# A change to a kernel

A Trainium2 kernel in raw Bass. Each change is traced through the code before it is run; then its result is given, and at the end why.

## The inputs

From the reference program:

~~~python
kernel_name = 'mk_gnn_preln_d4_gnn_r8_9b9afd'
~~~

The reference program's inputs, by name, type and shape:

~~~text
x: float32 [1250, 512]
src: int32 [20000]
dst: int32 [20000]
L0_gnn_W_l: float32 [512, 512]
L0_gnn_b_l: float32 [512]
L0_gnn_W_r: float32 [512, 512]
L0_gnn_gamma: float32 [512]
L0_gnn_beta: float32 [512]
L1_gnn_norm1_g: float32 [512]
L1_gnn_norm1_b: float32 [512]
L1_gnn_norm2_g: float32 [512]
L1_gnn_norm2_b: float32 [512]
L1_gnn_W_conv: float32 [512, 512]
L1_gnn_b_conv: float32 [512]
L1_gnn_Wq: float32 [512, 512]
L1_gnn_Wk: float32 [512, 512]
L1_gnn_Wv: float32 [512, 512]
L1_gnn_Wo: float32 [512, 512]
L1_gnn_proj: float32 [256, 64]
L2_gnn_Ws: float32 [8, 512, 64]
L2_gnn_Wb: float32 [8, 64]
L2_gnn_a_w: float32 [8, 128]
L2_gnn_a_b: float32 [8]
L3_gnn_W: float32 [512, 1536]
~~~

## The kernel

This version passes the check below. Parts that the changes do not touch are left out, as marked.

~~~python
from contextlib import ExitStack
import concourse.bass as bass
from concourse import mybir
ALU = mybir.AluOpType
ACT = mybir.ActivationFunctionType
AX = mybir.AxisListType.X
F32, BF16, F16 = mybir.dt.float32, mybir.dt.bfloat16, mybir.dt.float16
I32, I16 = mybir.dt.int32, mybir.dt.int16
RMAX = bass.bass_isa.ReduceOp.max
N, E, D = 1250, 20000, 512
TILES, ROWS = 10, 125
KD = D // 128
CHUNK = 125
PAIRS = E // (2 * CHUNK)
H, DH = 8, 64
VA = DH + 1
NPERF, MPERF = 256, 256
PB = NPERF // 128
EPS, KEPS = 1e-5, 1e-6
NEG = -1e30
CAP = 1e30
LEAD = 3
MAX_STEPS3 = ((), (), (0,), (1, 2), (3,), (4, 5), (6,), (7,), (8, 9), ())
HS = 2048.0
EXACT16 = 2048.0
TINY = 1e-30
HEAD_HALF = 5
SIZE = {F32: 4, I32: 4, BF16: 2, F16: 2, I16: 2}
def wide_matmul(pe, ps, rows, lhsT, rhs, start, stop):
    for lo, hi in ((0, 512), (512, 1024), (1024, N)):
        mm = pe.matmul(ps[0:rows, lo:hi], lhsT, rhs[:, lo:hi], start=start, stop=stop, skip_group_check=True)
    return mm
def block_at(ps, rows, t):
    at = 512 * (t // 4) + ROWS * (t % 4)
    return ps[0:rows, at:at + ROWS]
def blocks_out(copy, dst, ps, rows):
    banks = ps[0:rows, :].rearrange("p (b c) -> p b c", b=3)
    copy(dst[:, 0:1000].rearrange("p (b c) -> p b c", b=2), banks[:, 0:2, 0:500])
    return copy(dst[:, 1000:N], banks[:, 2, 0:250])
def gnn_program(nc, a, out, layers=4):
    ctx = ExitStack()
    with ctx:
        def sb(name, shape, dt=F32):
            return ctx.enter_context(nc.sbuf_tensor(name, shape, dt))
        def sem(name):
            return ctx.enter_context(nc.semaphore(name))
        x_nm = sb("x_nm", [128, TILES, D])
        cnt = sb("cnt", [128, TILES, N], I16)
        cntT = sb("cntT", [128, TILES, N], I16)
        ident = sb("ident", [128, 128])
        ident_bf = sb("ident_bf", [128, 128], BF16)
        sel = sb("sel", [3 * TILES, TILES, 128], BF16)
# ... lines 53 to 55 left out
        zero_bf = sb("zero_bf", [1, 512], BF16)
        deg_col = sb("deg_col", [128, TILES])
        row_sb = sb("row_sb", [3 * TILES, 2, ROWS], BF16)
        bn6 = sb("bn6", [128, TILES, 6])
# ... lines 60 to 62 left out
        vec = sb("vec", [128, 8, KD])
# ... lines 64 to 94 left out
        AW = 31584
        arena = sb("arena", [128, AW])
        def region(off, shape, dt=F32):
            n = 1
            for s in shape:
                n *= s
            words = (n * SIZE[dt] + 3) // 4
            assert off + words <= AW, (off, words)
            v = arena[:, off:off + words]
            if dt != F32:
                v = v.bitcast(dt)
            if len(shape) == 2:
                v = v.rearrange("p (a b) -> p a b", a=shape[0])
            if len(shape) == 3:
                v = v.rearrange("p (a b c) -> p a b c", a=shape[0], b=shape[1])
            return v
# ... lines 111 to 114 left out
        h_pair = [region(2560 * i, [TILES, D], F16) for i in range(2)]
        h32 = [region(12620 + 512 * i, [D]) for i in range(2)]
        G = 13644
        hot_src = [region(G + 625 * i, [N], BF16) for i in range(2)]
        hot_dst = [region(G + 1250 + 64 * i, [128], BF16) for i in range(2)]
        cnt_f = [region(G + 1400 + 1250 * i, [N]) for i in range(2)]
        iota_h = region(G + 3900, [N], F16)
        e_raw = region(G + 4530, [2, 2 * CHUNK], I32)
        e_f = region(G + 5030, [2, 2 * CHUNK])
        e_col = region(G + 5530, [2, PAIRS, 2])
        pair_mm = region(G + 5900, [2])
        pair_row = arena[0:1, G + 6000:G + 6160]
        tile_lo = arena[0:1, G + 6160:G + 6170]
        up_row = arena[0:1, G + 6200:G + 6280]
        down_row = arena[0:1, G + 6280:G + 6360]
        flag = [arena[0:1, G + 6400 + 800 * i:G + 7200 + 800 * i].rearrange("p (t q) -> p t q", t=TILES)
                for i in range(2)]
        bnd = arena[0:1, G + 8000:G + 8080].rearrange("p (r t) -> p r t", r=8)
        aggT = region(G, [KD, N])
        yT = region(G + 5000, [KD, N])
        w_nat = [region(G + 5000 + 2048 * i, [KD, D]) for i in range(2)]
        w_a = region(G + 10300, [KD, D])
        w_b = region(G + 12348, [KD, D])
        cntT_16 = [region(G + 14400 + 625 * i, [N], F16) for i in range(2)]
# ... lines 139 to 171 left out
        psW = [ctx.enter_context(nc.psum_tensor(f"wide{i}", [128, 1536], F32)) for i in range(2)]
        small = ctx.enter_context(nc.psum_tensor("small", [128, 1024], F32))
        psS = [small[:, 0:512], small[:, 512:1024]]
        def acc_view(ps):
            return ps[0:ROWS, 0:1024].rearrange("p (u c) -> p u c", u=2)[:, :, 0:HEAD_HALF * VA].rearrange(
                "p u (t d) -> p u t d", d=VA)
        names = """x_in edges_in vec_in w_in edges_f32 edges_turned edge_cols pair_bounds bounds_turned bounds_row
            pair_cols bounds_set consts_set hot0_made hot1_made hot0_free hot1_free tile_counted counts_f32
            counts_i16 counts_turning counts_turn_read deg_split deg_turned deg_row_out deg_wide deg_rows
            ln_ready h_made h_turned hT_made x_plus_h h1_made h_split cT_wide cT_used lo_wide lo_made lo_used agg_full agg_read w_turned w_turn_read y_full y_out
# ... lines 182 to 188 left out
        S = {n: sem(n) for n in names}
        block = ctx.enter_context(nc.Block())
        class Order:
            def __init__(self, eng, semaphore):
                self.eng, self.sem, self.base, self.n = eng, semaphore, 0, 0
            def __call__(self, ins):
                self.n += 1
                ins.then_inc(self.sem, 1)
                self.eng.wait_ge(self.sem, self.base + self.n)
        def phase_end(eng, n):
            eng.drain().then_inc(S["phase_done"], 1)
            eng.wait_ge(S["phase_done"], 5 * n)
        def s0_use(h, t):
            return TILES // 2 + (TILES + 1) * h + t + 2
        def s1_use(h, t):
            return TILES * h - TILES // 2 + t + 1
        def split_cols(eng, done, dst, rest, src):
            part = [dst[:, i, :] if len(dst.shape) == 3 else dst[:, :, i, :] for i in range(3)]
            done(eng.tensor_copy(part[0], src))
            done(eng.tensor_tensor(rest, src, part[0], ALU.subtract))
            done(eng.tensor_copy(part[1], rest))
            return eng.tensor_tensor(part[2], rest, part[1], ALU.subtract)
        def h_tiles(l):
            return TILES * min(l, 2) + KD * max(l - 2, 0)
        def has_big_count(eng):
            return eng.value_load(bounds_i[0:1, 3 * TILES:3 * TILES + 1], min_val=0, max_val=1)
        @block.sync
        def _(sp):
            col = "(k p) -> p k"
            sp.dma_start(e_raw[0:PAIRS, 0, :], a["dst"].rearrange("(p e) -> p e", p=PAIRS)).then_inc(S["edges_in"], 16)
            sp.dma_start(e_raw[0:PAIRS, 1, :], a["src"].rearrange("(p e) -> p e", p=PAIRS)).then_inc(S["edges_in"], 16)
            for t in range(0, TILES, 5):
                sp.dma_start(x_nm[0:ROWS, t:t + 5, :], a["x"].rearrange("(t p) f -> p t f", p=ROWS)[:, t:t + 5, :]).then_inc(S["x_in"], 16)
            with nc.allow_non_contiguous_dma(reason="feature vectors as columns, 4 bytes a partition"):
                for i, name in enumerate(["L0_gnn_b_l", "L0_gnn_gamma", "L0_gnn_beta", "L1_gnn_norm1_g",
                                          "L1_gnn_norm1_b", "L1_gnn_norm2_g", "L1_gnn_norm2_b", "L1_gnn_b_conv"]):
                    sp.dma_start(vec[:, i, :], a[name].rearrange(col, p=128)).then_inc(S["vec_in"], 16)
            for r in range(2):
                sp.dma_start(proj_nat[:, :, DH * r:DH * r + DH],
                             a["L1_gnn_proj"].rearrange("(b m) d -> m b d", m=128)).then_inc(S["vec_in"], 16)
            rows = "(k p) n -> p k n"
            phase_end(sp, 1)
            sp.dma_start(w_nat[0], a["L0_gnn_W_l"].rearrange(rows, p=128)).then_inc(S["w_in"], 16)
            sp.dma_start(w_nat[1], a["L0_gnn_W_r"].rearrange(rows, p=128)).then_inc(S["w_in"], 16)
            phase_end(sp, 2)
            sp.dma_start(w_a, a["L1_gnn_Wq"].rearrange(rows, p=128)).then_inc(S["w_in"], 16)
            sp.dma_start(w_b, a["L1_gnn_Wk"].rearrange(rows, p=128)).then_inc(S["w_in"], 16)
            sp.dma_start(wv, a["L1_gnn_Wv"].rearrange(rows, p=128)).then_inc(S["w_in"], 16)
            sp.dma_start(wo, a["L1_gnn_Wo"].rearrange(rows, p=128)).then_inc(S["w_in"], 16)
            phase_end(sp, 3)
            sp.dma_start(w_a, a["L1_gnn_W_conv"].rearrange(rows, p=128)).then_inc(S["w_in"], 16)
            phase_end(sp, 4)
            for k in range(KD):
                sp.dma_start(w_gat[:, k, :, :], a["L2_gnn_Ws"][:, 128 * k:128 * k + 128, :].rearrange("h p d -> p h d")).then_inc(S["w_in"], 16)
            sp.dma_start(wb_row, a["L2_gnn_Wb"].rearrange("h d -> (h d)").partition_broadcast(128)).then_inc(S["w_in"], 16)
            sp.dma_start(a_rows.rearrange("p h d -> p (h d)"), a["L2_gnn_a_w"].rearrange("h d -> (h d)").partition_broadcast(128)).then_inc(S["w_in"], 16)
            sp.dma_start(ab_row, a["L2_gnn_a_b"].partition_broadcast(128)).then_inc(S["w_in"], 16)
            phase_end(sp, 5)
            phase_end(sp, 6)
            w3 = a["L3_gnn_W"].rearrange(rows, p=128)
            sp.dma_start(w_k, w3[:, :, D:2 * D]).then_inc(S["w_in"], 16)
            sp.dma_start(w_q, w3[:, :, 0:D]).then_inc(S["w_in"], 16)
            sp.dma_start(w_v, w3[:, :, 2 * D:3 * D]).then_inc(S["w_in"], 16)
            phase_end(sp, 7)
            def stack(b, g):
                own = slice(DH * b, DH * b + DH)
                for dst, (top, low) in ((q12, (q_part[0], q_part[1])), (k11, (k_part[0], k_part[0])), (k22, (k_part[1], k_part[1])),
                                        (q13, (q_part[0], q_part[2])), (k31, (k_part[2], k_part[0]))):
                    sp.dma_start(dst[b][0:DH, :], top[own, g, :]).then_inc(S[f"stack{b}_set"], 16)
                    sp.dma_start(dst[b][DH:128, :], low[own, g, :]).then_inc(S[f"stack{b}_set"], 16)
            if layers >= 4:
                stack(0, 0)
                stack(1, 0)
                with sp.Fori(0, H // 2 - 1) as g:
                    for b in range(2):
                        sp.wait_ge(S["s0_full"], s0_use(2 * g + b, TILES - 1))
                        stack(b, g + 1)
            phase_end(sp, 8)
            sp.dma_start(out.rearrange("(t p) f -> p t f", p=ROWS), x_nm[0:ROWS, :, :]).then_inc(S["stored"], 16)
            sp.wait_ge(S["stored"], 16)
        @block.gpsimd
        def _(pool):
            done = Order(pool, S["pool_done"])
            pool.memset(ident[:, :], 1.0)
            pool.memset(sel[:, :, :], 0.0)
            pool.memset(half_c[:, :], 0.5)
            done(pool.memset(zero_bf[:, :], 0.0))
            done(pool.affine_select(out=ident[:, :], in_=ident[:, :], compare_op=ALU.is_equal, fill=0.0, base=0,
                                    pattern=[[-1, 128]], channel_multiplier=1))
            for r in range(3):
                done(pool.affine_select(out=sel[:, :, :], in_=sel[:, :, :], compare_op=ALU.not_equal, fill=1.0, base=-r * TILES,
                                        pattern=[[-1, TILES], [0, 128]], channel_multiplier=1))
            pool.tensor_copy(ident_bf[:, :], ident[:, :])
            many = dict(allow_small_or_imprecise_dtypes=True, channel_multiplier=0)
            done(pool.iota(tile_lo, pattern=[[ROWS, TILES]], base=0, **many))
            done(pool.iota(up_row, pattern=[[1, PAIRS]], base=1, **many))
            done(pool.iota(down_row, pattern=[[-1, PAIRS]], base=PAIRS, **many))
            pool.iota(iota_h[:, :], pattern=[[1, N]], base=0, **many).then_inc(S["consts_set"], 1)
            for t in range(TILES):
                pool.wait_ge(S["counts_f32"], t + 1)
                pool.tensor_copy(cnt[0:ROWS, t, :], cnt_f[t % 2][0:ROWS, :]).then_inc(S["counts_i16"], 1)
            phase_end(pool, 1)
            for t in range(TILES):
                pool.wait_ge(S["h_made"], t + 1)
                pool.tensor_tensor(x_nm[0:ROWS, t, :], x_nm[0:ROWS, t, :], h32[t % 2][0:ROWS, :], ALU.add).then_inc(S["x_plus_h"], 1)
            phase_end(pool, 2)
            pool.wait_ge(S["uk_max"], H)
# ... lines 296 to 308 left out
            def target_terms(h):
                pool.wait_ge(S["maxed"], TILES * (h + 1))
                z, z02 = zcol[0:ROWS, 0, :], zcol[0:ROWS, 1, :]
                done(pool.tensor_tensor(z, mcol[0:ROWS, h % 2, :], tcol[0:ROWS, h, :], ALU.add))
                done(pool.tensor_scalar(z02, z, 0.2, None, ALU.mult))
                done(pool.tensor_scalar(z, z, 0.0, 0.8, ALU.max, ALU.mult))
                done(pool.tensor_tensor(z, z, z02, ALU.add))
                pool.tensor_tensor(ucol[0:ROWS, 0, :], tcol[0:ROWS, h, :], z, ALU.subtract)
                done(pool.tensor_tensor(ucol[0:ROWS, 1, :], t02[0:ROWS, h, :], z, ALU.subtract))
                split_cols(pool, done, parts[0:ROWS, :, :, :], split_rest[0:ROWS, 0:2, :], ucol[0:ROWS, :, :]).then_inc(S["uw_cols"], 1)
# ... lines 319 to 326 left out
            def maxima_split(h):
                pool.wait_ge(S["m_made"], h + 1)
                done(pool.tensor_scalar(zcol[0:ROWS, 0, :], mcol[0:ROWS, 0, :], -1.0, None, ALU.mult))
                split_cols(pool, done, parts[0:ROWS, 0, :, :], split_rest[0:ROWS, 0, :], zcol[0:ROWS, 0, :]).then_inc(S["m_split"], 1)
# ... lines 331 to 335 left out
        def _(act):
            def copy(dst, src, **k):
                return act.activation(dst, src, ACT.Copy, **k)
            for t in range(TILES + 1):
                if t < TILES:
                    act.wait_ge(S["tile_counted"], t + 1)
                    if t >= 2:
                        act.wait_ge(S["counts_i16"], t - 1)
                        act.wait_ge(S["counts_turning"], 3 * (t - 1))
                    copy(cnt_f[t % 2][0:ROWS, :], psW[t % 2][0:ROWS, 0:N], accum_out=deg_col[0:ROWS, t:t + 1]).then_inc(S["counts_f32"], 1)
                if t >= 1:
                    for r, (lo, hi) in enumerate(((0, 4), (4, 8), (8, 10))):
                        n = 3 * (t - 1) + r
                        act.wait_ge(S["counts_turning"], n + 1)
                        src = psS[n % 2][0:ROWS, 0:(hi - lo) * ROWS].rearrange("p (b c) -> p b c", b=hi - lo)
                        copy(cntT[0:ROWS, lo:hi, (t - 1) * ROWS:t * ROWS], src).then_inc(S["counts_turn_read"], 1)
            act.wait_ge(S["deg_turned"], 1)
            copy(row_sb[:, 0, :], psS[1][0:3 * TILES, 0:ROWS]).then_inc(S["deg_row_out"], 1)
            roots = [0]
            def take_root(rows, cols):
                roots[0] += 1
                act.wait_ge(S["var_ready"], roots[0])
                act.activation(root[0:rows, 0:cols], var_eps[0:rows, 0:cols], ACT.Sqrt).then_inc(S["root_out"], 1)
            def upper_part(l, t):
                act.wait_ge(S["h_made"], TILES * l + t + 1)
                act.mul(h_pair[0][0:ROWS, t, :], h32[t % 2][0:ROWS, :], HS).then_inc(S["h1_made"], 1)
            def relu_norm(l):
                take_root(ROWS, TILES)
                act.wait_ge(S["ln_ready"], l + 1)
                for t in range(TILES):
                    if l < 2 and t >= 2:
                        act.wait_ge(S["h_turned"], h_tiles(l) + t - 1)
                        act.wait_ge(S["h_split"], TILES * l + t - 1)
                        if l == 0:
                            act.wait_ge(S["x_plus_h"], t - 1)
                    dst = h32[t % 2][0:ROWS, :] if l < 2 else h_nm[0:ROWS, t, :]
                    act.activation(dst, x_nm[0:ROWS, t, :], ACT.Relu, bias=nbias[0:ROWS, t:t + 1],
                                   scale=rstd[0:ROWS, t:t + 1]).then_inc(S["h_made"], 1)
                    if l < 2 and t >= 1:
                        upper_part(l, t - 1)
                if l < 2:
                    upper_part(l, TILES - 1)
            def widen(l, big):
                for half in range(2):
                    for j in range(TILES):
                        n = TILES * (2 * l + half) + j
                        if j >= 2:
                            act.wait_ge(S["cT_used"], n - 1)
                        elif n >= TILES:
                            act.wait_ge(S["agg_full"], 2 * l + half)
                        copy(cntT_16[j % 2][0:ROWS, :], cntT[0:ROWS, j, :]).then_inc(S["cT_wide"], 1)
                    with act.If(big > 0):
                        for j in range(TILES):
                            n = TILES * (2 * l + half) + j
                            if j >= 2:
                                act.wait_ge(S["lo_used"], n - 1)
                            else:
                                act.wait_ge(S["cT_used"], TILES * (2 * l + half) + TILES - 1 + j)
                            copy(cntT_16[j % 2][0:ROWS, :], cntT[0:ROWS, j, :]).then_inc(S["lo_wide"], 1)
            phase_end(act, 1)
            big = has_big_count(act)
            relu_norm(0)
            for n in range(2 * KD):
                act.wait_ge(S["w_turned"], n + 1)
                w = (w_a, w_b)[n // KD]
                copy(w[:, n % KD, :], psS[n % 2][:, :]).then_inc(S["w_turn_read"], 1)
            widen(0, big)
            for f in range(KD):
                act.wait_ge(S["y_full"], f + 1)
                act.activation(yT[:, f, :], psW[f % 2][:, 0:N], ACT.Identity, bias=bl_c[:, f:f + 1]).then_inc(S["y_out"], 1)
            take_root(128, KD)
# ... lines 407 to 410 left out
            if layers >= 2:
# ... lines 412 to 416 left out
                act.wait_ge(S["proj_turned"], 1)
                copy(projT[:, :], psW[1][:, 1024:1024 + MPERF]).then_inc(S["proj_out"], 1)
                act.wait_ge(S["kbias_set"], 1)
                for h in range(H):
# ... lines 421 to 453 left out
                def b_row_in(h):
                    act.wait_ge(S["b_turned"], h + 1)
                    copy(row_sb[:, 0, :], psS[1][0:3 * TILES, 0:ROWS]).then_inc(S["b_rows"], 1)
                def b_out(h, b):
                    act.wait_ge(S["b_wide"], h + 1)
                    blocks_out(copy, b_row[b][0:ROWS, :], psW[0], ROWS).then_inc(S["b_out"], 1)
                def uw_row_in(h):
                    act.wait_ge(S["uw_turned"], h + 1)
                    copy(row_sb[:, :, :].rearrange("p r c -> p (r c)"), psS[1][0:3 * TILES, 0:2 * ROWS]).then_inc(S["uw_rows"], 1)
                def uw_out(h, b, r):
                    act.wait_ge(S["uw_wide"], 2 * h + r + 1)
                    blocks_out(copy, (u_row, w_row)[r][b][0:ROWS, :], psW[0], ROWS).then_inc(S["uw_out"], 1)
# ... lines 466 to 495 left out
            if layers >= 4:
                relu_norm(3)
                for n in range(2 * KD):
# ... lines 499 to 501 left out
                    act.wait_ge(S["proj3_rest"], n + 1)
                    copy(part[1][:, n % KD, :], psW[n % 2][:, 0:N]).then_inc(S["proj3_2"], 1)
                phase_end(act, 7)
                def head(h):
                    act.wait_ge(S["s0_full"], s0_use(h, -1))
                    copy(row_sb[:, 0, :], psW[0][0:3 * TILES, 0:ROWS]).then_inc(S["s0_free"], 1)
                    for t in range(TILES):
                        act.wait_ge(S["s0_full"], s0_use(h, t))
                        act.wait_ge(S["prob_made"], H * TILES + h * TILES + t - 1)
                        act.activation(ex3[t % 2][0:ROWS, :], psW[0][0:ROWS, 0:N], ACT.Exp).then_inc(S["s0_free"], 1)
# ... lines 512 to 517 left out
        def _(dve):
            done = Order(dve, S["dve_done"])
            tt, ts, stt = dve.tensor_tensor, dve.tensor_scalar, dve.scalar_tensor_tensor
            def take_wait():
                dve.sem_inc(S["waits_taken"], 1)
            dve.wait_ge(S["edges_in"], 32)
            dve.tensor_copy(e_f[0:PAIRS, :, :], e_raw[0:PAIRS, :, :]).then_inc(S["edges_f32"], 1)
            dve.wait_ge(S["edges_f32"], 1)
            dve.tensor_reduce(pair_mm[0:PAIRS, 0:1], e_f[0:PAIRS, 0, :], AX, ALU.max)
            dve.tensor_reduce(pair_mm[0:PAIRS, 1:2], e_f[0:PAIRS, 0, :], AX, ALU.min).then_inc(S["pair_bounds"], 1)
            dve.wait_ge(S["edges_turned"], 1)
            src = psS[0][0:ROWS, 0:4 * PAIRS].rearrange("e (s g p) -> e s p g", s=2, g=2)
            for s in range(2):
                c = dve.tensor_copy(e_col[0:ROWS, s, :, :], src[:, s, :, :])
            c.then_inc(S["edge_cols"], 1)
            dve.wait_ge(S["bounds_turned"], 1)
            dve.wait_ge(S["consts_set"], 1)
            done(dve.tensor_copy(pair_row, psS[1][0:1, 0:2 * PAIRS]))
            shape = [1, TILES, PAIRS]
# ... lines 537 to 559 left out
            c.then_inc(S["bounds_set"], 1)
            dve.wait_ge(S["bounds_set"], 1)
            for g in range(2):
                dve.sem_inc(S[f"hot{g}_free"], 1)
            for t in range(TILES):
                first, start, end = (dve.value_load(bounds_i[0:1, i * TILES + t:i * TILES + t + 1], min_val=m,
                                                    max_val=TILES * PAIRS - (1 - m) if i else PAIRS - 1)
                                     for i, m in ((0, 0), (1, 0), (2, 1)))
                with dve.Fori(start, end) as n:
                    k = nc.s_assert_within(n - start + first, 0, PAIRS - 1,
                                           skip_runtime_bounds_check_because="first + (end - start) <= PAIRS by construction")
                    for g in range(2):
                        dve.wait_ge(S[f"hot{g}_free"], n + 1)
                        ts(hot_src[g][0:ROWS, :], iota_h[0:ROWS, :], e_col[0:ROWS, 1, k, g:g + 1], None, ALU.is_equal)
                        ts(hot_dst[g][0:ROWS, 0:ROWS], iota_h[0:ROWS, t * ROWS:(t + 1) * ROWS],
                           e_col[0:ROWS, 0, k, g:g + 1], None, ALU.is_equal).then_inc(S[f"hot{g}_made"], 1)
            roots = [0]
            def rsqrt(dst, var):
                rows, cols = dst.shape
                ts(var_eps[0:rows, 0:cols], var, EPS, None, ALU.add).then_inc(S["var_ready"], 1)
                roots[0] += 1
                dve.wait_ge(S["root_out"], roots[0])
                done(dve.reciprocal(dst, root[0:rows, 0:cols]))
            def ln_stats(l):
                if l == 0:
                    dve.wait_ge(S["x_in"], 32)
                for t in range(TILES):
                    s = dve.bn_stats(bn6[0:ROWS, t, :], x_nm[0:ROWS, t, :])
                done(s)
                for t in range(TILES):
                    s = dve.bn_aggr(mv[0:ROWS, t, :], bn6[0:ROWS, t, :])
                done(s)
                rsqrt(rstd[0:ROWS, :], mv[0:ROWS, :, 1])
                stt(nbias[0:ROWS, :], mv[0:ROWS, :, 0], -1.0, rstd[0:ROWS, :], ALU.mult, ALU.mult).then_inc(S["ln_ready"], 1)
                if l < 2:
                    for t in range(TILES):
                        dve.wait_ge(S["h_turned"], h_tiles(l) + t + 1)
                        dve.tensor_copy(hT[:, :, t * ROWS:(t + 1) * ROWS], psS[t % 2][:, 0:KD * ROWS].rearrange("p (k c) -> p k c", k=KD)).then_inc(S["hT_made"], 1)
                        dve.wait_ge(S["h1_made"], TILES * l + t + 1)
                        stt(h_pair[1][0:ROWS, t, :], h32[t % 2][0:ROWS, :], HS, h_pair[0][0:ROWS, t, :], ALU.mult, ALU.subtract).then_inc(S["h_split"], 1)
                    return
                for k in range(KD):
                    dve.wait_ge(S["h_turned"], h_tiles(l) + k + 1)
                    blocks_out(dve.tensor_copy, hT[:, k, :], psW[k % 2], 128).then_inc(S["hT_made"], 1)
            def low_counts(l, half, big):
                with dve.If(big > 0):
                    for j in range(TILES):
                        dve.wait_ge(S["lo_wide"], TILES * (2 * l + half) + j + 1)
                        tt(cntT_16[j % 2][0:ROWS, :], cntT[0:ROWS, j, :], cntT_16[j % 2][0:ROWS, :], ALU.subtract).then_inc(S["lo_made"], 1)
            def bn_over_nodes(src, ready, gamma, beta, s_out, b_out):
                for f in range(KD):
# ... lines 611 to 621 left out
            def add_back(base):
                for t in range(TILES):
                    dve.wait_ge(S["z_turned"], base + t + 1)
                    tt(x_nm[0:ROWS, t, :], x_nm[0:ROWS, t, :], psS[t % 2][0:ROWS, :], ALU.add).then_inc(S["x_updated"], 1)
            def sums(h, b, layer, ps):
                dve.wait_ge(S["prob_used"], (layer * H + h + 1) * TILES)
                acc = acc_view(ps)
                rd = rden[0:ROWS, b, :]
                rd2 = rd.rearrange("p (u t) -> p u t", u=2)
                done(ts(rd2, acc[:, :, :, DH], TINY, None, ALU.max))
                done(dve.reciprocal(rd, rd))
                done(tt(head_sum[0:ROWS, :, :, :], acc[:, :, :, 0:DH], rd2.unsqueeze(3).to_broadcast([ROWS, 2, HEAD_HALF, DH]), ALU.mult))
                xs = x_nm[0:ROWS, :, :].rearrange("p t (h d) -> p t h d", h=H)[:, :, h, :]
                tt(xs, xs, head_sum[0:ROWS, :, :, :].rearrange("p u t d -> p (u t) d"), ALU.add).then_inc(S["acc_read"], 1)
# ... lines 636 to 662 left out
                bn_over_nodes(hT, lambda f: dve.wait_ge(S["hT_made"], h_tiles(2)), g1_c, b1_c, scl1, shf1).then_inc(S["bn1_ready"], 1)
# ... lines 664 to 719 left out
            if layers >= 3:
# ... lines 721 to 737 left out
                def largest(h, b, k):
                    if not (isinstance(h, int) and h == 0 and k < 2):
                        dve.wait_ge(S["maxed"], h * TILES + k - 1)
                    take_wait()
                    dve.tensor_tensor_reduce(junk[0:ROWS, k % 2, :], b_row[b][0:ROWS, :], mask[0:ROWS, k, :], 1.0, 2 * NEG,
                                             ALU.add, ALU.max, mcol[0:ROWS, b, k:k + 1]).then_inc(S["maxed"], 1)
                def make_prob(n, k, ordered=True):
                    dve.wait_ge(S["ex_made"], n + 1)
                    if ordered:
                        dve.wait_ge(S["prob_used"], n - 1)
                    stt(prob[k % 2][0:ROWS, :], ex2[k % 2][0:ROWS, :], CAP, cntT[0:ROWS, k, :],
                        ALU.min, ALU.mult).then_inc(S["prob_made"], 1)
# ... lines 750 to 766 left out
                SUM_STEPS = 3
# ... lines 768 to 789 left out
            if layers >= 4:
# ... lines 791 to 803 left out
                def maximum(t, i, use):
                    dve.wait_ge(S[f"s{i}_full"], use)
                    take_wait()
                    return dve.tensor_tensor_reduce(psW[i][0:ROWS, 0:N], psW[i][0:ROWS, 0:N], mask3[0:ROWS, t, :], 1.0, 2 * NEG,
                                                    ALU.add, ALU.max, mcol[0:ROWS, 0, t:t + 1])
# ... lines 809 to 823 left out
                for t in range(TILES):
                    maximum(t, t % 2, t // 2 + 1).then_inc(S[f"s{t % 2}_free"], 1)
                dve.drain().then_inc(S["m_made"], 1)
                head3(0, True, None)
# ... lines 828 to 839 left out
        def _(pe):
            def turn(dst, src, k):
                return pe.transpose(dst, src, ident[0:k, 0:k])
            def turn_parts(ps, src):
                return pe.matmul(ps[0:3 * TILES, 0:ROWS], src.rearrange("p r t -> p (r t)"), ident_bf[0:ROWS, 0:ROWS], start=True, stop=True)
            pe.wait_ge(S["consts_set"], 1)
            pe.wait_ge(S["edges_f32"], 1)
            for s in range(2):
                for g in range(2):
                    at = (2 * s + g) * PAIRS
                    m = turn(psS[0][0:CHUNK, at:at + PAIRS], e_f[0:PAIRS, s, g * CHUNK:(g + 1) * CHUNK], PAIRS)
            m.then_inc(S["edges_turned"], 1)
            pe.wait_ge(S["pair_bounds"], 1)
            for r in range(2):
                m = turn(psS[1][0:1, r * PAIRS:(r + 1) * PAIRS], pair_mm[0:PAIRS, r:r + 1], PAIRS)
            m.then_inc(S["bounds_turned"], 1)
            pe.wait_ge(S["bounds_set"], 1)
            def turn_counts(t):
                pe.wait_ge(S["counts_f32"], t + 1)
                for r, (lo, hi) in enumerate(((0, 4), (4, 8), (8, 10))):
                    n = 3 * t + r
                    if n >= 2:
                        pe.wait_ge(S["counts_turn_read"], n - 1)
                    if n == 2:
                        pe.wait_ge(S["edge_cols"], 1)
                    for j in range(lo, hi):
                        m = turn(psS[n % 2][0:ROWS, (j - lo) * ROWS:(j - lo + 1) * ROWS], cnt_f[t % 2][0:ROWS, j * ROWS:(j + 1) * ROWS], ROWS)
                    m.then_inc(S["counts_turning"], 1)
            def zero_matmul(ps, start, stop):
                for lo, hi in ((0, 512), (512, 1024), (1024, N)):
                    mm = pe.matmul(ps[0:ROWS, lo:hi], zero_bf[:, 0:ROWS], zero_bf[:, 0:hi - lo], start=start, stop=stop)
                return mm
            for t in range(TILES):
# ... lines 873 to 876 left out
                if t == 0:
                    pe.wait_ge(S["edge_cols"], 1)
                zero_matmul(psW[t % 2], True, False)
                with pe.Fori(start, end) as n:
                    for g in range(2):
                        pe.wait_ge(S[f"hot{g}_made"], n + 1)
                        wide_matmul(pe, psW[t % 2], ROWS, hot_dst[g][0:ROWS, 0:ROWS], hot_src[g][0:ROWS, :], False, False).then_inc(S[f"hot{g}_free"], 1)
                zero_matmul(psW[t % 2], False, True).then_inc(S["tile_counted"], 1)
                if t >= 1:
                    turn_counts(t - 1)
            turn_counts(TILES - 1)
            pe.wait_ge(S["counts_turn_read"], 3 * TILES)
            pe.wait_ge(S["deg_split"], 1)
            turn_parts(psS[1], parts[0:ROWS, 0, :, :]).then_inc(S["deg_turned"], 1)
            pe.wait_ge(S["deg_row_out"], 1)
            def spread(ps, row, signal):
                for t in range(TILES):
                    m = pe.matmul(block_at(ps, 128, t), sel[:, t, :], row, start=True, stop=True)
                m.then_inc(signal, 1)
            spread(psW[0], row_sb[:, 0, :], S["deg_wide"])
            phase_end(pe, 1)
            def turn_h(l):
                if l < 2:
                    for t in range(TILES):
                        pe.wait_ge(S["h_made"], TILES * l + t + 1)
                        if t >= 2:
                            pe.wait_ge(S["hT_made"], h_tiles(l) + t - 1)
                        for k in range(KD):
                            m = turn(psS[t % 2][:, k * ROWS:(k + 1) * ROWS], h32[t % 2][0:ROWS, 128 * k:128 * k + 128], ROWS)
                        m.then_inc(S["h_turned"], 1)
                    return
                for k in range(KD):
                    if k >= 2:
                        pe.wait_ge(S["hT_made"], h_tiles(l) + k - 1)
                    for t in range(TILES):
                        if k == 0:
                            pe.wait_ge(S["h_made"], TILES * l + t + 1)
                        m = turn(block_at(psW[k % 2], 128, t), h_nm[0:ROWS, t, 128 * k:128 * k + 128], ROWS)
                    m.then_inc(S["h_turned"], 1)
            def zero_all(ps, start, stop):
                for lo, hi in ((0, 512), (512, 1024), (1024, N)):
                    mm = pe.matmul(ps[:, lo:hi], zero_bf[:, 0:128], zero_bf[:, 0:hi - lo], start=start, stop=stop, skip_group_check=True)
                return mm
            def aggregate(l, big):
                def tile(half, j, start):
                    for kk in range(2):
                        k = 2 * half + kk
                        for part in h_pair:
                            m = wide_matmul(pe, psW[kk], 128, part[0:ROWS, j, 128 * k:128 * k + 128], cntT_16[j % 2][0:ROWS, :],
                                            start and part is h_pair[0], False)
                    return m
                pe.wait_ge(S["h_split"], TILES * (l + 1))
                for half in range(2):
                    if half == 1:
                        pe.wait_ge(S["agg_read"], l * KD + 2)
                    first = TILES * (2 * l + half)
                    for j in range(TILES):
                        pe.wait_ge(S["cT_wide"], first + j + 1)
                        tile(half, j, j == 0).then_inc(S["cT_used"], 1)
                    with pe.If(big > 0):
                        for j in range(TILES):
                            pe.wait_ge(S["lo_made"], first + j + 1)
                            tile(half, j, False).then_inc(S["lo_used"], 1)
                    for kk in range(2):
                        m = zero_all(psW[kk], False, True)
                    m.then_inc(S["agg_full"], 1)
            def turn_back(base):
                for t in range(TILES):
                    if t >= 2:
                        pe.wait_ge(S["x_updated"], base + t - 1)
                    for k in range(KD):
                        m = turn(psS[t % 2][0:ROWS, 128 * k:128 * k + 128], yT[:, k, t * ROWS:(t + 1) * ROWS], 128)
                    m.then_inc(S["z_turned"], 1)
            big = has_big_count(pe)
            turn_h(0)
            pe.wait_ge(S["w_in"], 32)
            pe.wait_ge(S["hT_made"], TILES)
            for n in range(2 * KD):
                if n >= 2:
                    pe.wait_ge(S["w_turn_read"], n - 1)
                w = w_nat[n // KD]
                for o in range(KD):
                    m = turn(psS[n % 2][:, 128 * o:128 * o + 128], w[:, o, 128 * (n % KD):128 * (n % KD) + 128], 128)
                m.then_inc(S["w_turned"], 1)
            aggregate(0, big)
            pe.wait_ge(S["w_turn_read"], 2 * KD)
            pe.wait_ge(S["agg_read"], KD)
            for f in range(KD):
                if f >= 2:
# ... lines 966 to 973 left out
            if layers >= 2:
                turn_h(1)
                pe.wait_ge(S["w_in"], 16 * 6)
                pe.wait_ge(S["hT_made"], h_tiles(2))
                for r, w in enumerate((w_a, w_b)):
                    for f in range(KD):
# ... lines 980 to 1002 left out
                def features(r, h):
                    p = slice(DH * (h % 2), DH * (h % 2) + DH)
                    for b in range(PB):
                        at = NPERF * (h // 2) + 128 * b
                        m = pe.matmul(psW[h % 2][:, MPERF * b:MPERF * b + MPERF], qkT[p, r, at:at + 128], projT[p, :], start=True, stop=True)
                    return m
# ... lines 1009 to 1076 left out
                pe.wait_ge(S["hT_made"], h_tiles(3))
# ... lines 1078 to 1086 left out
                def b_turn(h):
                    turn_parts(psS[1], b_parts[0:ROWS, h, :, :]).then_inc(S["b_turned"], 1)
                def b_spread(h):
                    pe.wait_ge(S["b_rows"], h + 1)
                    if not isinstance(h, int) or h >= 2:
                        pe.wait_ge(S["uw_out"], 2 * h - 2)
                    elif h == 1:
                        pe.wait_ge(S["b_out"], 1)
                    spread(psW[0], row_sb[:, 0, :], S["b_wide"])
                def uw_turn(h):
                    pe.wait_ge(S["uw_cols"], h + 1)
                    for r in range(2):
                        m = turn_parts(psS[1][:, r * ROWS:(r + 1) * ROWS], parts[0:ROWS, r, :, :])
                    m.then_inc(S["uw_turned"], 1)
                def uw_spread(h, r):
                    if r == 0:
                        pe.wait_ge(S["uw_rows"], h + 1)
                        if not isinstance(h, int) or h < H - 1:
                            pe.wait_ge(S["b_out"], h + 2)
                    else:
                        pe.wait_ge(S["uw_out"], 2 * h + 1)
                    spread(psW[0], row_sb[:, r, :], S["uw_wide"])
                def weigh(h, layer, t, ps, prob):
                    pe.wait_ge(S["prob_made"], (layer * H + h) * TILES + t + 1)
                    if t == 0:
                        pe.wait_ge(S["acc_read"], layer * H + h)
                    acc = acc_view(ps)
                    for i in range(TILES):
                        m = pe.matmul(acc[:, i // HEAD_HALF, i % HEAD_HALF, :], prob[t % 2][0:ROWS, i * ROWS:(i + 1) * ROWS],
                                      v_aug[0:ROWS, t, h, :], start=(t == 0 and i % HEAD_HALF == 0), stop=(t == TILES - 1),
                                      skip_group_check=True)
                    m.then_inc(S["prob_used"], 1)
# ... lines 1119 to 1153 left out
                pe.wait_ge(S["hT_made"], h_tiles(4))
# ... lines 1155 to 1173 left out
                def score_for_max(b, t, i, use):
                    pe.wait_ge(S[f"s{i}_free"], use)
                    own = slice(t * ROWS, (t + 1) * ROWS)
                    wide_matmul(pe, psW[i], ROWS, q12[b][:, own], k11[b], True, False)
                    wide_matmul(pe, psW[i], ROWS, q12[b][:, own], k22[b], False, True).then_inc(S[f"s{i}_full"], 1)
                def maxima_row(h):
                    pe.wait_ge(S["m_split"], h + 1)
                    pe.wait_ge(S["s0_free"], s0_use(h, -1))
                    turn_parts(psW[0], parts[0:ROWS, 0, :, :]).then_inc(S["s0_full"], 1)
# ... lines 1183 to 1220 left out
INS = ["x", "src", "dst", "L0_gnn_W_l", "L0_gnn_b_l", "L0_gnn_W_r", "L0_gnn_gamma", "L0_gnn_beta", "L1_gnn_norm1_g",
       "L1_gnn_norm1_b", "L1_gnn_norm2_g", "L1_gnn_norm2_b", "L1_gnn_W_conv", "L1_gnn_b_conv", "L1_gnn_Wq", "L1_gnn_Wk",
       "L1_gnn_Wv", "L1_gnn_Wo", "L1_gnn_proj", "L2_gnn_Ws", "L2_gnn_Wb", "L2_gnn_a_w", "L2_gnn_a_b", "L3_gnn_W"]
def kernel(**inputs):
# ... lines 1225 to 1229 left out
    for name in INS:
        arr = np.ascontiguousarray(inputs[name])
        arrays[f"in_{name}"] = arr
        aps[name] = nc.dram_tensor(f"in_{name}", arr.shape, mybir.dt.from_np(arr.dtype), kind="ExternalInput").ap()
    out = nc.dram_tensor("out", (N, D), F32, kind="ExternalOutput").ap()
# ... lines 1235 to 1238 left out
~~~

## The check

Each version is built for the chip and then run in the instruction-level simulator with its race detector on. The run must end, and the outputs must be finite and agree with the reference within bounds. A version can fail by a data race, a semaphore race, a deadlock, NaN or inf, wrong values, a read of memory that it has not written, or a refusal by the build. The simulator fills memory that was never written with NaN and refuses most reads of bytes that still belong to an earlier tile.

## Change 1, to the kernel above

~~~diff
--- before.py
+++ after.py
@@ -115,8 +115,8 @@
         h_pair = [region(2560 * i, [TILES, D], F16) for i in range(2)]
         h32 = [region(12620 + 512 * i, [D]) for i in range(2)]
         G = 13644
-        hot_src = [region(G + 625 * i, [N], BF16) for i in range(2)]
-        hot_dst = [region(G + 1250 + 64 * i, [128], BF16) for i in range(2)]
+        hot_src = region(10120, [2, 2, N], BF16)
+        hot_dst = region(G, [2, 2, 128], BF16)
         cnt_f = [region(G + 1400 + 1250 * i, [N]) for i in range(2)]
         iota_h = region(G + 3900, [N], F16)
         e_raw = region(G + 4530, [2, 2 * CHUNK], I32)
@@ -132,7 +132,7 @@
         bnd = arena[0:1, G + 8000:G + 8080].rearrange("p (r t) -> p r t", r=8)
         aggT = region(G, [KD, N])
         yT = region(G + 5000, [KD, N])
-        w_nat = [region(G + 5000 + 2048 * i, [KD, D]) for i in range(2)]
+        w_nat = [region(G + 8100 + 7600 * i, [KD, D]) for i in range(2)]
         w_a = region(G + 10300, [KD, D])
         w_b = region(G + 12348, [KD, D])
         cntT_16 = [region(G + 14400 + 625 * i, [N], F16) for i in range(2)]
@@ -175,7 +175,7 @@
         def acc_view(ps):
             return ps[0:ROWS, 0:1024].rearrange("p (u c) -> p u c", u=2)[:, :, 0:HEAD_HALF * VA].rearrange(
                 "p u (t d) -> p u t d", d=VA)
-        names = """x_in edges_in vec_in w_in edges_f32 edges_turned edge_cols pair_bounds bounds_turned bounds_row
+        names = """ident_set sel_set x_in edges_in vec_in w_in edges_f32 edges_turned edge_cols pair_bounds bounds_turned bounds_row
             pair_cols bounds_set consts_set hot0_made hot1_made hot0_free hot1_free tile_counted counts_f32
             counts_i16 counts_turning counts_turn_read deg_split deg_turned deg_row_out deg_wide deg_rows
             ln_ready h_made h_turned hT_made x_plus_h h1_made h_split cT_wide cT_used lo_wide lo_made lo_used agg_full agg_read w_turned w_turn_read y_full y_out
@@ -217,6 +217,9 @@
             col = "(k p) -> p k"
             sp.dma_start(e_raw[0:PAIRS, 0, :], a["dst"].rearrange("(p e) -> p e", p=PAIRS)).then_inc(S["edges_in"], 16)
             sp.dma_start(e_raw[0:PAIRS, 1, :], a["src"].rearrange("(p e) -> p e", p=PAIRS)).then_inc(S["edges_in"], 16)
+            rows = "(k p) n -> p k n"
+            sp.dma_start(w_nat[0], a["L0_gnn_W_l"].rearrange(rows, p=128)).then_inc(S["w_in"], 16)
+            sp.dma_start(w_nat[1], a["L0_gnn_W_r"].rearrange(rows, p=128)).then_inc(S["w_in"], 16)
             for t in range(0, TILES, 5):
                 sp.dma_start(x_nm[0:ROWS, t:t + 5, :], a["x"].rearrange("(t p) f -> p t f", p=ROWS)[:, t:t + 5, :]).then_inc(S["x_in"], 16)
             with nc.allow_non_contiguous_dma(reason="feature vectors as columns, 4 bytes a partition"):
@@ -226,10 +229,7 @@
             for r in range(2):
                 sp.dma_start(proj_nat[:, :, DH * r:DH * r + DH],
                              a["L1_gnn_proj"].rearrange("(b m) d -> m b d", m=128)).then_inc(S["vec_in"], 16)
-            rows = "(k p) n -> p k n"
             phase_end(sp, 1)
-            sp.dma_start(w_nat[0], a["L0_gnn_W_l"].rearrange(rows, p=128)).then_inc(S["w_in"], 16)
-            sp.dma_start(w_nat[1], a["L0_gnn_W_r"].rearrange(rows, p=128)).then_inc(S["w_in"], 16)
             phase_end(sp, 2)
             sp.dma_start(w_a, a["L1_gnn_Wq"].rearrange(rows, p=128)).then_inc(S["w_in"], 16)
             sp.dma_start(w_b, a["L1_gnn_Wk"].rearrange(rows, p=128)).then_inc(S["w_in"], 16)
@@ -269,21 +269,22 @@
         @block.gpsimd
         def _(pool):
             done = Order(pool, S["pool_done"])
-            pool.memset(ident[:, :], 1.0)
-            pool.memset(sel[:, :, :], 0.0)
+            many = dict(allow_small_or_imprecise_dtypes=True, channel_multiplier=0)
+            done(pool.memset(ident[:, :], 1.0))
+            pool.affine_select(out=ident[:, :], in_=ident[:, :], compare_op=ALU.is_equal, fill=0.0, base=0,
+                               pattern=[[-1, 128]], channel_multiplier=1).then_inc(S["ident_set"], 1)
+            pool.iota(tile_lo, pattern=[[ROWS, TILES]], base=0, **many)
+            pool.iota(up_row, pattern=[[1, PAIRS]], base=1, **many)
+            done(pool.iota(down_row, pattern=[[-1, PAIRS]], base=PAIRS, **many))
+            done(pool.memset(zero_bf[:, :], 0.0))
+            pool.iota(iota_h[:, :], pattern=[[1, N]], base=0, **many).then_inc(S["consts_set"], 1)
             pool.memset(half_c[:, :], 0.5)
-            done(pool.memset(zero_bf[:, :], 0.0))
-            done(pool.affine_select(out=ident[:, :], in_=ident[:, :], compare_op=ALU.is_equal, fill=0.0, base=0,
-                                    pattern=[[-1, 128]], channel_multiplier=1))
+            done(pool.memset(sel[:, :, :], 0.0))
             for r in range(3):
                 done(pool.affine_select(out=sel[:, :, :], in_=sel[:, :, :], compare_op=ALU.not_equal, fill=1.0, base=-r * TILES,
                                         pattern=[[-1, TILES], [0, 128]], channel_multiplier=1))
-            pool.tensor_copy(ident_bf[:, :], ident[:, :])
-            many = dict(allow_small_or_imprecise_dtypes=True, channel_multiplier=0)
-            done(pool.iota(tile_lo, pattern=[[ROWS, TILES]], base=0, **many))
-            done(pool.iota(up_row, pattern=[[1, PAIRS]], base=1, **many))
-            done(pool.iota(down_row, pattern=[[-1, PAIRS]], base=PAIRS, **many))
-            pool.iota(iota_h[:, :], pattern=[[1, N]], base=0, **many).then_inc(S["consts_set"], 1)
+            pool.wait_ge(S["ident_set"], 1)
+            pool.tensor_copy(ident_bf[:, :], ident[:, :]).then_inc(S["sel_set"], 1)
             for t in range(TILES):
                 pool.wait_ge(S["counts_f32"], t + 1)
                 pool.tensor_copy(cnt[0:ROWS, t, :], cnt_f[t % 2][0:ROWS, :]).then_inc(S["counts_i16"], 1)
@@ -336,19 +337,23 @@
         def _(act):
             def copy(dst, src, **k):
                 return act.activation(dst, src, ACT.Copy, **k)
+            for n in range(2 * KD):
+                act.wait_ge(S["w_turned"], n + 1)
+                w = (w_a, w_b)[n // KD]
+                copy(w[:, n % KD, :], psW[n % 2][:, 512 * (n // 2 % 3):512 * (n // 2 % 3) + 512]).then_inc(S["w_turn_read"], 1)
             for t in range(TILES + 1):
+                if t >= 1:
+                    for r, (lo, hi) in enumerate(((0, 4), (4, 8), (8, 10))):
+                        n = 3 * (t - 1) + r
+                        act.wait_ge(S["counts_turning"], n + 1)
+                        src = psS[n % 2][0:ROWS, 0:(hi - lo) * ROWS].rearrange("p (b c) -> p b c", b=hi - lo)
+                        copy(cntT[0:ROWS, lo:hi, (t - 1) * ROWS:t * ROWS], src).then_inc(S["counts_turn_read"], 1)
                 if t < TILES:
                     act.wait_ge(S["tile_counted"], t + 1)
                     if t >= 2:
                         act.wait_ge(S["counts_i16"], t - 1)
                         act.wait_ge(S["counts_turning"], 3 * (t - 1))
                     copy(cnt_f[t % 2][0:ROWS, :], psW[t % 2][0:ROWS, 0:N], accum_out=deg_col[0:ROWS, t:t + 1]).then_inc(S["counts_f32"], 1)
-                if t >= 1:
-                    for r, (lo, hi) in enumerate(((0, 4), (4, 8), (8, 10))):
-                        n = 3 * (t - 1) + r
-                        act.wait_ge(S["counts_turning"], n + 1)
-                        src = psS[n % 2][0:ROWS, 0:(hi - lo) * ROWS].rearrange("p (b c) -> p b c", b=hi - lo)
-                        copy(cntT[0:ROWS, lo:hi, (t - 1) * ROWS:t * ROWS], src).then_inc(S["counts_turn_read"], 1)
             act.wait_ge(S["deg_turned"], 1)
             copy(row_sb[:, 0, :], psS[1][0:3 * TILES, 0:ROWS]).then_inc(S["deg_row_out"], 1)
             roots = [0]
@@ -395,10 +400,6 @@
             phase_end(act, 1)
             big = has_big_count(act)
             relu_norm(0)
-            for n in range(2 * KD):
-                act.wait_ge(S["w_turned"], n + 1)
-                w = (w_a, w_b)[n // KD]
-                copy(w[:, n % KD, :], psS[n % 2][:, :]).then_inc(S["w_turn_read"], 1)
             widen(0, big)
             for f in range(KD):
                 act.wait_ge(S["y_full"], f + 1)
@@ -520,6 +521,8 @@
             tt, ts, stt = dve.tensor_tensor, dve.tensor_scalar, dve.scalar_tensor_tensor
             def take_wait():
                 dve.sem_inc(S["waits_taken"], 1)
+            def x_stats(t):
+                return dve.bn_stats(bn6[0:ROWS, t, :], x_nm[0:ROWS, t, :])
             dve.wait_ge(S["edges_in"], 32)
             dve.tensor_copy(e_f[0:PAIRS, :, :], e_raw[0:PAIRS, :, :]).then_inc(S["edges_f32"], 1)
             dve.wait_ge(S["edges_f32"], 1)
@@ -560,8 +563,12 @@
             c.then_inc(S["bounds_set"], 1)
             dve.wait_ge(S["bounds_set"], 1)
             for g in range(2):
-                dve.sem_inc(S[f"hot{g}_free"], 1)
+                dve.sem_inc(S[f"hot{g}_free"], 2)
             for t in range(TILES):
+                if t == 1:
+                    dve.wait_ge(S["x_in"], 32)
+                if t >= 1:
+                    x_stats(t - 1)
                 first, start, end = (dve.value_load(bounds_i[0:1, i * TILES + t:i * TILES + t + 1], min_val=m,
                                                     max_val=TILES * PAIRS - (1 - m) if i else PAIRS - 1)
                                      for i, m in ((0, 0), (1, 0), (2, 1)))
@@ -570,8 +577,8 @@
                                            skip_runtime_bounds_check_because="first + (end - start) <= PAIRS by construction")
                     for g in range(2):
                         dve.wait_ge(S[f"hot{g}_free"], n + 1)
-                        ts(hot_src[g][0:ROWS, :], iota_h[0:ROWS, :], e_col[0:ROWS, 1, k, g:g + 1], None, ALU.is_equal)
-                        ts(hot_dst[g][0:ROWS, 0:ROWS], iota_h[0:ROWS, t * ROWS:(t + 1) * ROWS],
+                        ts(hot_src[0:ROWS, n % 2, g, :], iota_h[0:ROWS, :], e_col[0:ROWS, 1, k, g:g + 1], None, ALU.is_equal)
+                        ts(hot_dst[0:ROWS, n % 2, g, 0:ROWS], iota_h[0:ROWS, t * ROWS:(t + 1) * ROWS],
                            e_col[0:ROWS, 0, k, g:g + 1], None, ALU.is_equal).then_inc(S[f"hot{g}_made"], 1)
             roots = [0]
             def rsqrt(dst, var):
@@ -581,10 +588,8 @@
                 dve.wait_ge(S["root_out"], roots[0])
                 done(dve.reciprocal(dst, root[0:rows, 0:cols]))
             def ln_stats(l):
-                if l == 0:
-                    dve.wait_ge(S["x_in"], 32)
-                for t in range(TILES):
-                    s = dve.bn_stats(bn6[0:ROWS, t, :], x_nm[0:ROWS, t, :])
+                for t in range(0 if l else TILES - 1, TILES):
+                    s = x_stats(t)
                 done(s)
                 for t in range(TILES):
                     s = dve.bn_aggr(mv[0:ROWS, t, :], bn6[0:ROWS, t, :])
@@ -842,7 +847,7 @@
                 return pe.transpose(dst, src, ident[0:k, 0:k])
             def turn_parts(ps, src):
                 return pe.matmul(ps[0:3 * TILES, 0:ROWS], src.rearrange("p r t -> p (r t)"), ident_bf[0:ROWS, 0:ROWS], start=True, stop=True)
-            pe.wait_ge(S["consts_set"], 1)
+            pe.wait_ge(S["ident_set"], 1)
             pe.wait_ge(S["edges_f32"], 1)
             for s in range(2):
                 for g in range(2):
@@ -853,6 +858,17 @@
             for r in range(2):
                 m = turn(psS[1][0:1, r * PAIRS:(r + 1) * PAIRS], pair_mm[0:PAIRS, r:r + 1], PAIRS)
             m.then_inc(S["bounds_turned"], 1)
+            pe.wait_ge(S["w_in"], 32)
+            for n in range(2 * KD):
+                if n >= 6:
+                    pe.wait_ge(S["w_turn_read"], n - 5)
+                w = w_nat[n // KD]
+                for o in range(KD):
+                    at = 512 * (n // 2 % 3) + 128 * o
+                    m = turn(psW[n % 2][:, at:at + 128], w[:, o, 128 * (n % KD):128 * (n % KD) + 128], 128)
+                m.then_inc(S["w_turned"], 1)
+            pe.wait_ge(S["w_turn_read"], 2 * KD)
+            pe.wait_ge(S["consts_set"], 1)
             pe.wait_ge(S["bounds_set"], 1)
             def turn_counts(t):
                 pe.wait_ge(S["counts_f32"], t + 1)
@@ -880,12 +896,13 @@
                 with pe.Fori(start, end) as n:
                     for g in range(2):
                         pe.wait_ge(S[f"hot{g}_made"], n + 1)
-                        wide_matmul(pe, psW[t % 2], ROWS, hot_dst[g][0:ROWS, 0:ROWS], hot_src[g][0:ROWS, :], False, False).then_inc(S[f"hot{g}_free"], 1)
+                        wide_matmul(pe, psW[t % 2], ROWS, hot_dst[0:ROWS, n % 2, g, 0:ROWS], hot_src[0:ROWS, n % 2, g, :], False, False).then_inc(S[f"hot{g}_free"], 1)
                 zero_matmul(psW[t % 2], False, True).then_inc(S["tile_counted"], 1)
                 if t >= 1:
                     turn_counts(t - 1)
             turn_counts(TILES - 1)
             pe.wait_ge(S["counts_turn_read"], 3 * TILES)
+            pe.wait_ge(S["sel_set"], 1)
             pe.wait_ge(S["deg_split"], 1)
             turn_parts(psS[1], parts[0:ROWS, 0, :, :]).then_inc(S["deg_turned"], 1)
             pe.wait_ge(S["deg_row_out"], 1)
@@ -949,17 +966,7 @@
                     m.then_inc(S["z_turned"], 1)
             big = has_big_count(pe)
             turn_h(0)
-            pe.wait_ge(S["w_in"], 32)
-            pe.wait_ge(S["hT_made"], TILES)
-            for n in range(2 * KD):
-                if n >= 2:
-                    pe.wait_ge(S["w_turn_read"], n - 1)
-                w = w_nat[n // KD]
-                for o in range(KD):
-                    m = turn(psS[n % 2][:, 128 * o:128 * o + 128], w[:, o, 128 * (n % KD):128 * (n % KD) + 128], 128)
-                m.then_inc(S["w_turned"], 1)
             aggregate(0, big)
-            pe.wait_ge(S["w_turn_read"], 2 * KD)
             pe.wait_ge(S["agg_read"], KD)
             for f in range(KD):
                 if f >= 2:
~~~

### Trace

1. Diff in order.
 - Arena: `hot_src` becomes [2,2,N] BF16 at 10120, `hot_dst` [2,2,128] at G. `w_nat` moves to G+8100 and G+15700.
 - Names: `ident_set` and `sel_set` are added.
 - SP: the two L0 weight loads move ahead of phase 1.
 - Pool: the constants are reordered, with new signals.
 - ACT: the weight copies move into phase 0, read psW banks, and turned-count reads precede `cnt_f` copies.
 - DVE: `x_stats` runs between tiles, `hot{g}_free` starts at 2, and slots are indexed by `n % 2`.
 - PE: the weight turns move to phase 0 in psW. The early wait becomes `ident_set`, and a `sel_set` wait is added. The waits `w_in` 32 and `w_turn_read` 8 move, while `hT_made` TILES goes.

2. Arena words, with G = 13644. `hot_src` holds 4·1250·2/4 = 2500 words, so 10120..12620, ending exactly where `h32` starts. `hot_dst` holds 256 words, G..G+256, below `cnt_f` at G+1400. `w_nat[0]` is G+8100..G+10148, above `bnd` (ends G+8080) and below `w_a` (G+10300). `w_a` and `w_b` end at G+14396, `cntT_16` at G+15650, and `w_nat[1]` spans G+15700..G+17748 = 31392, under AW = 31584. Lines 111 to 114 and 139 to 171 are left out, so other regions in those words cannot be checked. The printed regions do not collide in phase 0.

3. Does yT, G+5000..G+10000, damage `w_nat[0]`? It is first written by ACT after `y_full` in phase 1. PE has finished every weight turn before `phase_end(pe, 1)`, whose drain and wait of 5 separate them. The `aggT` and `hot_dst` overlap is separated by the same barrier.

4. Hot slots. DVE adds 2 to each free semaphore and waits `n + 1`. Trip n=0 needs 1, n=1 needs 2, both present. Trip n=2 needs 3, so PE has consumed n=0, the last user of slot 0. At n=401 the need is 402, so 400 trips (0..399) are consumed and slot 1's trip 399 is free. n is cumulative over tiles, as the old `n + 1` waits already required, so the last trip and tile boundaries follow the same formula. PE waits `hot{g}_made` n+1, signalled by the second `ts`. VectorE is strict FIFO, so `hot_src`, written just before, is complete too. The free increment sits on the last of three matmuls, and matmuls complete in order.

5. Can two increments of `hot{g}_free` satisfy one wait in either order? PE's first increment needs `hot{g}_made` 1, produced after DVE's own `sem_inc`. The two sources are therefore ordered, and later increments are all PE's.

6. Dynamic indices. `n % 2` selects one of two slots of a four-dimensional view; partitions remain dim 0 (0:125). The offsets are 0 or 2500 BF16 elements in `hot_src` and 0 or 256 in `hot_dst`, both element-aligned. DVE already uses a register index in `e_col[..., k, ...]`. How the builder bounds a modulo is not visible; it remains a small uncertainty.

7. Weight turns. SP gives `w_in` 16 twice and no other `w_in` DMA precedes phase 2, so 32 means both landed. PE has waited `ident_set`, which follows a waited memset and the select. Bank indices by n are 0,0,1,1,2,2,0,0, alternating psW[0] and psW[1]. n=6 waits `w_turn_read` 1, so n=0's bank was read; n=7 waits 2. ACT therefore reads a different bank from the one PE writes. Each turn fills 4·128 = 512 fp32, one bank, and ACT copies the same 512. `w_turn_read` 8 is awaited before `zero_matmul(psW[0], True, False)`, so the start clears banks already read.

8. Does phase 0 deadlock at its head? PE reaches the turns after `edges_turned` and `bounds_turned`, whose DVE inputs need only edge DMAs. ACT waits only on `w_turned`. DVE goes on to `bounds_set` without ACT. The chain moves.

9. ACT's swapped order. At t=1, ACT wants `counts_turning` 1..3. PE issues these after tile 1's matmuls in `turn_counts(0)`, needing `counts_f32` 1, set at ACT t=0. n=2 needs `counts_turn_read` 1, which ACT supplies. At t=5, PE needs `counts_f32` 5 for `turn_counts(4)`; ACT set it before entering the reads for tile 4. At t=10 only the reads for tile 9 remain, and PE's final `turn_counts(9)` needs 10, already given. Lines 873 to 876, holding PE's psW reuse wait, are left out; a wait for tile t-2's copy would be met, as that copy precedes the reads of tile t-2. `cnt_f` reuse still waits for Pool's `counts_i16` and for the turns.

10. Pool constants. `tile_lo`, `up_row`, `down_row` and `zero_bf` precede waited instructions, and `iota_h` itself raises `consts_set`; DVE and PE wait for it before use. `sel` is cleared, waited, then selected three times, each waited. `ident_bf` reads `ident` after `ident_set` and raises `sel_set`. PE waits it before `turn_parts` and `spread`. Could `half_c`, now after `consts_set`, be read early? No printed line reads it. In Pool order it precedes the waited sel memset and phase end. `done` counts its own calls, so seven instead of eight shifts nothing.

11. LayerNorm statistics. DVE waits `x_in` 32 at t=1, then writes `bn6` slots 0..8 for t=1..9. `ln_stats(0)` writes slot 9 only and `done(s)` waits for it; the FIFO engine has completed the earlier nine. For l=1 the range is 0..9 as before. Pool changes `x_nm` only after `h_made`, which follows `ln_ready`, so no statistic sees a changed x.

12. The removed `hT_made` TILES wait: can PE read hT in the y matmuls before DVE's copy? `aggregate` waits `h_split` 10. DVE raises `h_split` for tile 9 after issuing all ten hT copies, on a strict FIFO engine, so those copies are complete. The removed `w_turn_read` 8 was taken in phase 0 before PE counting, so `w_a` and `w_b` are written. Lines 966 to 973 are left out; their operands now have these orders behind them.

13. psS between turns: the weight turns no longer use it. `turn_h(0)` starts after the phase barrier, and its last reads precede `h_split` 10. `w_in` totals remain 6 DMAs for the `16 * 6` wait.

14. Weighing. No printed line shows a fault. The riskiest new access is the PE read of hT with its direct wait gone, closed by `pe.wait_ge(S["h_split"], TILES * (l + 1))`. The hot slots are next, closed by the initial 2 with wait `n + 1`. Remaining doubt lies in unseen arena regions and the builder's treatment of `n % 2`. The forecast is that this version passes.

Verdict before the run: it passes the check (chance of passing: 84 in 100).

### Result

The version failed with a data race.

~~~text
RaceCondition: Single-core race (core 0)
READ(vec) without proper synchronization with prior op WRITE(vec) that updates vec_in to 16, but this READ only waited on vec_in >= 0. The prior op is SDMA packets on HWDGE queue of SP (qSPDynamicHW) engines 0,1,2,3,4,5,6,7,8,9,10,11,12,13,14,15 (#6 on engine 0).
Prior Instruction I-58 :  SP DMACopy out=[dt.float32@vec_set:[[32, 128], [1, 4], [1, 1]]] in=[dt.float32@in_L0_gnn_b_l_set:[[1, 128], [128, 4], [1, 1]]] queue=qSPDynamicHW mode=Copy oob_is_err=True cce_op=AluOpType.bypass single_packet=False ant_dge_precooked=True  update:S[vec_in]+=16
Current Instruction I-874 : ACT Activation wait:S[y_full]>=1 out=[dt.float32@arena_set+18644:[[31584, 128], [1, 1250]]] in=[dt.float32@wide0_set:[[1536, 128], [1, 1250]], dt.float32@vec_set:[[32, 128], [1, 1]], 1, 0] func=ActivationFunctionType.Identity  update:S[y_out]++1
~~~

## Trying a fix

The message names the ACT `Identity` activation of the y loop, whose bias is a column of `vec`. Its knowledge of `vec_in` is 0, while the SP load of `L0_gnn_b_l` brings it to 16. No printed line waits for `vec_in`. Before the change SP issued the two L0 weight loads after all `vec_in` loads. The Trainium skill's DMA page says that a completion increment lands after every earlier write of its engine, so PE's `w_in` 32 covered `vec` on the way to `y_full`. The diff moves those loads ahead of the vectors, so `w_in` 32 no longer covers them. A repair by a wait on `vec_in` placed behind all ten loads must ask for all ten completions, 8 vectors plus 2 projections, 160. SP's wait before `phase_end(sp, 1)` gives that to every engine, so also to gamma, beta and `proj_nat`, which an ACT wait alone would reach only indirectly.

~~~diff
--- before.py
+++ after.py
@@ -230,4 +230,5 @@
                 sp.dma_start(proj_nat[:, :, DH * r:DH * r + DH],
                              a["L1_gnn_proj"].rearrange("(b m) d -> m b d", m=128)).then_inc(S["vec_in"], 16)
+            sp.wait_ge(S["vec_in"], 160)
             phase_end(sp, 1)
             phase_end(sp, 2)
~~~

SP cannot add its `phase_done` increment before all ten loads have landed, and ACT passes the first phase end only at 5, so the bias read is ordered. The count 160 is the full sum of SP's increments, all issued before the wait, so it can neither hang nor pass on a partial total. `x_in` has its own wait on DVE. What remains is a second fault past the first y activation, perhaps through left-out arena regions; that looks unlikely. Chance of passing: 91 in 100.

The patched version passed the check.

The run confirms that the full total of 160, taken before the first barrier, orders the bias read; the patched version was not run on a chip. It cures the fault but adds more order than that read needs: all five engines now enter phase 1 only after the ten loads, where `relu_norm(0)` and `widen(0, big)` could have overlapped them. The change itself is kept whole. No other printed place shows the same slip.

## Why change 1 failed

The rule that decides the case is that a DMA's semaphore increment lands only after every earlier write of that SDMA engine, from the Trainium skill's page on DMA. Before the change the late weight loads, 128 partitions over all 16 engines, carried that order. PE's wait for them preceded `w_turned`, for which ACT waited. After the move the weight loads, like the `x_in` loads, precede the vector loads, so no awaited load follows those before the read. SP's `phase_end` alone drains the engine and does not wait for its DMAs. A chip has no guarantee either, and a late load would give a stale bias; the long gap before the read makes that unlikely (not run).

The trace in hindsight. No step visited `vec_in`. Step 7 followed the moved loads only as producers of `w_in`: "no other `w_in` DMA precedes phase 2, so 32 means both landed". That count is right, but it was assumed that moving `sp.dma_start(w_nat[0], ...)` affected only readers of `w_nat`.

Step 12 did list removed waits, and asked what they gave for `hT`, `w_a` and `w_b`. It did not ask which earlier DMAs on SP's queue the late `w_in` 32 had also covered.

The printed code was enough to raise the question, though not to settle it: the definition of `bl_c` and PE's lines 966 to 973 are left out, and the message confirms that the bias is read from `vec`. ACT's printed lines hold no `vec_in` wait before the y loop. After the move, the only loads issued behind the first `vec` load, before `phase_end(sp, 2)`, are further `vec_in` loads. Step 14 ranked the `hT` read as riskiest, although `h_split` closes it, and missed the bias read. Its sentence "Remaining doubt lies in unseen arena regions and the builder's treatment of `n % 2`" and its forecast of a pass are therefore false.

To carry over. When a DMA is moved ahead of others on its HWDGE queue, list the loads it used to follow, and check that each use of their bytes is ordered, directly or through other engines, after a wait for their own full count or for the full count of a later DMA on that same queue covering the same SDMA engines.
